# A change to a kernel

A Trainium2 kernel in raw Bass. Each change is traced through the code before it is run; then its result is given, and at the end why.

## The inputs

From the reference program:

~~~python
kernel_name = 'mk_recurrent_d1_jaxref_r4_699e76'
~~~

The reference program's inputs, by name, type and shape:

~~~text
L0_attn_x: float32 [4, 512, 512]
L0_attn_wq: float32 [2048, 512]
L0_attn_wk: float32 [512, 512]
L0_attn_wv: float32 [512, 512]
L0_attn_wo: float32 [512, 2048]
L0_ffn_gate_w: float32 [512, 1536]
L0_ffn_up_w: float32 [512, 1536]
L0_ffn_down_w: float32 [1536, 512]
L0_ffn_gate_scale: float32 [1536]
L0_ffn_up_scale: float32 [1536]
L0_ffn_down_scale: float32 [512]
~~~

## The kernel

This version passes the check below. Parts that the changes do not touch are left out, as marked.

~~~python
from contextlib import ExitStack
import concourse.bass as bass
from concourse import mybir
F32 = mybir.dt.float32
F32R = mybir.dt.float32r
BF16 = mybir.dt.bfloat16
I32 = mybir.dt.int32
ALU = mybir.AluOpType
ACT = mybir.ActivationFunctionType
P = 128
NB, S, D = 4, 512, 512
H, HKV, DH = 16, 4, 128
FF = 1536
EPS = 1e-5
KT = D // P
# ... lines 16 to 18 left out
HG = H // HKV
PT = 1 + HG
ROT = DH // 2
HALF = S // 2
BLOCKS = [(2, 0, 2, 2, 2), (2, 2, 2, 2, 2), (3, 0, HG, 3, 1), (0, 0, HG, 1, 1), (1, 0, HG, 1, 1), (0, 0, HG, 0, 1)]
NBL = len(BLOCKS)
OTILES = [(slice(0, 2), slice(HALF, S)), (slice(2, 4), slice(HALF, S)),
          (slice(0, HG), slice(P, 2 * P)), (slice(0, HG), slice(0, P))]
ODONE = [2, 2, 4, 5]
OF_BLOCK = [0, 1, None, 2, 2, 3]
NOT = len(OTILES)
LAG = 3
VD = HALF // P
QD = HG // 2
SC = QD
NEL = SC + NBL
SRING = 5
# ... lines 36 to 42 left out
LGROUPS = [(0, 2), (2, 4), (4, 8), (8, 12), (12, 16)]
# ... lines 44 to 53 left out
TRING = 3
QK = 1 + HG
# ... lines 56 to 81 left out
def attention_mlp_kernel(nc, x_nat, x_t, attn_w, wv_tab, out_w, mlp_w, scales, rope_tab, decay_tab, q_decay_tab,
                         k_decay_tab, ident_in, out):
    ctx = ExitStack()
    with ctx:
        sem = lambda name: ctx.enter_context(nc.semaphore(name))
# ... lines 87 to 95 left out
        k_decay = sb("k_decay", [P, NG, VD, HG])
# ... lines 97 to 99 left out
        xn0 = sb("xn0", [P, 2, KT, S], F32R)
# ... lines 101 to 113 left out
        aw = sb("aw", [P, 2, PT, KT, P], F32R)
# ... lines 115 to 142 left out
        q_r = sb("q_r", [P, 2, HG, S], F32R)
        k_r = sb("k_r", [P, 2, S], F32R)
        kn_r = sb("kn_r", [P, 2, NQ, Q4, VD], F32R)
        kt_sb = sb("kt_sb", [P, NQ, 2, Q4, VD])
        v_r = sb("v_r", [P, 2, TT, DH], F32R)
        vd_r = sb("vd_r", [P, VD, 2, S], F32R)
        d_sb = sb("d_sb", [P, SRING, S])
        d_r = sb("d_r", [P, SRING, 2, S], F32R)
        decay = sb("decay", [P, HG, 2, P])
        q_decay = sb("q_decay", [P, HG, HALF])
        assert nc.sbuf_base <= gu_end
        st_r = sb("st_r", [P, 2, HG, DH], F32R)
        ow = sb("ow", [P, 2, HG, D], F32R)
        o_r = sb("o_r", [P, 2, HG, S], F32R)
        acc = sb("acc", [P, NB, KT, S])
        fin = stage_all[:].rearrange("p (u t) s -> p u t s", t=2)
        bank = [ctx.enter_context(nc.psum_tensor(f"bank{i}", [P, 512], F32)) for i in range(8)]
        down_ps = bank[0:4]
        gu_ps = bank[4:7]
        sc_ps = bank[0:3]
        o_ps = [bank[3], bank[6], bank[7], bank[3]]
        inter_ps = o_ps[0:2]
        proj_ps = [bank[4], bank[5], bank[0], bank[1], bank[2]]
        out_ps = [bank[4], bank[6], bank[5], bank[4]]
        def st_bank(n):
            return bank[7] if is_first(n) else bank[3]
        def o_bank(i, last):
            return bank[4] if last and i == NOT - 1 else o_ps[i]
        tail_ps = [bank[5], bank[0], bank[3], bank[1], bank[2], bank[6]]
        SHORT = 4
        ON_DVE = (3, 5)
        TAIL = [(0, slice(HALF, S)), (1, slice(HALF, S)), (2, slice(0, S)), (3, slice(0, S)), (0, slice(0, HALF)), (1, slice(0, HALF))]
        def tail_in(u):
            return tail_sb[:, :, u, :]
        def proj_bank(n, tile):
            return ([bank[4], bank[5], bank[6], bank[4], bank[5]] if is_first(n) else proj_ps)[tile]
# ... lines 179 to 184 left out
        def xn_of(s):
            return xn12[:, s - 1] if s in (1, 2) else xn0[:]
# ... lines 187 to 204 left out
        aw_hi = sem("aw_hi"); aw_lo = sem("aw_lo"); ow_hi = sem("ow_hi"); ow_lo = sem("ow_lo")
        proj_d = sem("proj_d"); turned = sem("turned"); rot_d = sem("rot_d"); qk_sum = sem("qk_sum")
        qk_hi = sem("qk_hi"); qk_lo = sem("qk_lo")
# ... lines 208 to 214 left out
        score_d = sem("score_d"); decayed = sem("decayed"); q_decayed = sem("q_decayed")
        d_hi = sem("d_hi"); d_lo = sem("d_lo"); d_used = sem("d_used"); st_hi = sem("st_hi"); st_lo = sem("st_lo")
        o_hi = sem("o_hi"); o_lo = sem("o_lo"); out_d = sem("out_d"); acc_d = sem("acc_d")
        fin_p = sem("fin_p"); fin_d = sem("fin_d")
        last_lo = sem("last_lo"); pre_p = sem("pre_p"); pre_d = sem("pre_d")
        tail_out = sem("tail_out"); tail_acc = sem("tail_acc"); tail_p = sem("tail_p"); tail_d = sem("tail_d")
# ... lines 221 to 223 left out
        def ready(m, down=False):
# ... lines 225 to 227 left out
        def slot(e):
            return (e + VD) % SRING
        def prior(n, e):
            return n * NEL + (e - SRING + 1 if e >= SRING else e + SRING - NEL + 1 if e < NEL - SRING else e - NEL + 1)
# ... lines 232 to 242 left out
        def _(sp):
            def load_x(i):
                if i >= 3 * TT:
                    sp.wait_ge(stats_d, i - 1)
                elif i >= XRING:
                    sp.wait_ge(ln_t, i - XRING + 1)
                sp.dma_start(stage[:, NAT[i], :], x_nat[ORDER[i // TT], :, i % TT, :]).then_inc(x_in[NAT[i]], 16)
            def load_xt(s, k):
                if s == 2 and k < 2:
                    sp.wait_ge(ln_t, 2 * TT)
                elif s == 2:
                    sp.wait_ge(stats_d, 2 * TT + k - 1)
                elif k < 2:
# ... lines 256 to 258 left out
                sp.dma_start(stage[:, TURNED[s][k], :], x_t[k, :, bass.ts(ORDER[s], S)]).then_inc(xt_in[k], 16)
# ... lines 260 to 272 left out
            def load_w(m):
                if m >= WRING:
                    sp.wait_ge(w_ready, ready(m - WRING, down=True))
# ... lines 276 to 279 left out
            def spill_last(i):
                a, k = i // 2, i % 2 * 2
                sp.wait_ge(ln_lo, NB * TT)
                sp.dma_start(xn_dram[ORDER[NB - 1], :, a, k:k + 2, :], xn0[:, a, k:k + 2, :].bitcast(F32)).then_inc(xn_out, 16)
            def store_gates(s):
                for d in range(KT):
                    sp.wait_ge(gate_d, s * KT + d + 1)
                    sp.dma_start(g_dram[d, :, bass.ts(ORDER[s], S)], gout[:, d, :]).then_inc(gate_out, 16)
# ... lines 288 to 290 left out
            def load_aw(g):
                sp.dma_start(stage[:, 0:PT, :], attn_w[g]).then_inc(aw_in, 16)
# ... lines 293 to 358 left out
            for s in (2, 3):
                store_gates(s - 2)
                for m in range(MT):
# ... lines 362 to 369 left out
                    if (s, m) == AW_AT:
                        sp.wait_ge(ln_lo, NB * TT)
                        sp.dma_start(stage[:, 0:PT, :], attn_w[0]).then_inc(aw_in, 16)
# ... lines 373 to 375 left out
            sp.wait_ge(aw_lo, PT)
            sp.dma_start(stage[:, 0:HG, :], out_w[0]).then_inc(ow_in, 16)
# ... lines 378 to 384 left out
            def load_v(b, g):
                sp.dma_start(v_r[:].bitcast(F32), v_dram[b, g]).then_inc(v_in, 16)
# ... lines 387 to 399 left out
            def load_xn(n, b):
                sp.wait_ge(proj_d, n * PT + PT)
                sp.dma_start(xn0[:].bitcast(F32), xn_dram[b]).then_inc(xn_in, 16)
            def load_fin(b, u):
                if b >= 1:
                    sp.wait_ge(stored[u], 16 * b)
                sp.dma_start(fin[:, u, 0, :], x_t[u, :, bass.ts(b, S)]).then_inc(fin_ld[u], 16)
                sp.dma_start(fin[:, u, 1, :], g_dram[u, :, bass.ts(b, S)]).then_inc(fin_ld[u], 16)
            def store_fin(b, u):
                sp.wait_ge(fin_d, b * KT + u + 1)
                sp.dma_start(out[u, :, bass.ts(b, S)], fin[:, u, 0, :]).then_inc(stored[u], 16)
            def group(g, final):
                for b in range(NB):
# ... lines 413 to 421 left out
                    if final and b == 0:
                        sp.wait_ge(ow_lo, g * HG + HG)
                        for u in range(2):
                            load_fin(b, u)
                    if b == 0 and not final:
                        sp.wait_ge(ow_lo, g * HG + HG)
                        load_aw(g + 1)
                    if b == NB - 1 and not final:
                        sp.wait_ge(aw_lo, g * PT + 2 * PT)
                        sp.dma_start(stage[:, 0:HG, :], out_w[g + 1]).then_inc(ow_in, 16)
                    if not (final and b == NB - 1):
                        move_k(n + 1)
                        sp.wait_ge(d_used, n * NEL + NEL)
# ... lines 435 to 438 left out
                    elif final and b < NB - 1:
# ... lines 440 to 456 left out
            def load_tail(u):
                tokens = slice((NB - 1) * S, NB * S)
                if u == 0:
                    sp.wait_ge(proj_d, NG * NB * PT)
                sp.dma_start(tail_in(u)[:, 0, :], x_t[u, :, tokens]).then_inc(tail_ld[u], 16)
                sp.dma_start(tail_in(u)[:, 1, :], g_dram[u, :, tokens]).then_inc(tail_ld[u], 16)
            def last_stores():
                for k, (u, cols) in enumerate(TAIL):
# ... lines 465 to 467 left out
                    sp.dma_start(out[u, :, (NB - 1) * S + cols.start:(NB - 1) * S + cols.stop],
                                 tail_in(u)[:, 0, cols]).then_inc(tail_stored, 16)
# ... lines 470 to 480 left out
        def _(act):
            def norm_hi(i):
                s, j = divmod(i, TT)
                act.wait_ge(ln_t, i + 1)
                act.copy(xn_of(s)[:, 0, :, bass.ts(j, P)],
# ... lines 486 to 502 left out
            def silu_gate(s, m):
# ... lines 504 to 507 left out
                elif s >= 2:
# ... lines 509 to 529 left out
            def aw_split_hi(g, t):
                act.wait_ge(aw_in, g * 16 + 16)
                act.copy(aw[:, 0, t, :, :], stage[:, t, :]).then_inc(aw_hi, 1)
# ... lines 533 to 535 left out
            def v_round(v):
# ... lines 537 to 540 left out
                if v == 2 * TT:
                    act.wait_ge(w_ready, ready(MT - 1, down=True))
                elif v in (2 * TT + 2, 2 * TT + 3):
                    act.wait_ge(raw_d, v - 2 * TT - 1)
                elif v >= 3 * TT:
# ... lines 546 to 594 left out
            for s in (2, 3):
                for m in range(MT):
# ... lines 597 to 607 left out
                    if s == 3 and AW_FROM <= m < AW_FROM + PT:
# ... lines 609 to 614 left out
            def ow_split_hi(g, h):
# ... lines 616 to 618 left out
                act.copy(ow[:, 0, h, :], stage[:, h, :]).then_inc(ow_hi, 1)
            def qk_round(n, r):
                first = is_first(n)
                act.wait_ge(qk_sum, n * QK + r + 1)
                if not first:
                    act.wait_ge(score_d, n * NBL)
                dst = k_r[:, 0, :] if r == 0 else q_r[:, 0, r - 1, :]
                act.copy(dst, rot1[:, r % RRING, :]).then_inc(qk_hi, 1)
            def turn(n, r):
                first = is_first(n)
                ps = proj_bank(n, r)
                act.wait_ge(proj_d, n * PT + r + 1)
                if r >= RRING:
                    act.wait_ge(qk_sum, n * QK + r - RRING + 1)
                elif r == 0 and not first:
                    act.wait_ge(qk_sum, n * QK)
                act.copy(rot2[0:ROT, r % RRING, :], ps[ROT:, :])
                act.copy(rot2[ROT:, r % RRING, :], ps[0:ROT, :]).then_inc(turned, 1)
            def st_round(n):
                act.wait_ge(state_d, n + 1)
                act.copy(st_r[:, 0, :, :], st_bank(n)[:].rearrange("p (h e) -> p h e", h=HG)).then_inc(st_hi, 1)
            def decayed_round(n, e):
                if e < SC:
                    act.wait_ge(q_decayed, n * HG + 2 * e + 2)
                else:
                    act.wait_ge(decayed, n * NBL + e - SC + 1)
                if e >= SRING:
                    act.wait_ge(d_used, prior(n, e))
                else:
                    if_later(n, lambda: act.wait_ge(d_used, prior(n, e)))
                act.copy(d_r[:, slot(e), 0, :], d_sb[:, slot(e), :]).then_inc(d_hi, 1)
            def projections(n, beside={}):
                for other in beside.get(0, ()):
                    other()
                for r in range(1, QK):
# ... lines 654 to 659 left out
                for other in beside.get(QK, ()):
                    other()
                decayed_round(n, 0)
                qk_round(n, QK - 1)
# ... lines 664 to 670 left out
            def o_round(n, i, last=False):
                act.wait_ge(d_used, n * NEL + SC + ODONE[i] + 1)
# ... lines 673 to 675 left out
                act.copy(o_r[:, 0, hs, qs], o_bank(i, last)[:].rearrange("p (h c) -> p h c", h=hs.stop - hs.start)).then_inc(o_hi, 1)
            def step(n, g, b, start=False, edge=False, final=False, last=False):
# ... lines 678 to 687 left out
                for i in range(2, NOT):
# ... lines 689 to 694 left out
                if edge:
                    beside = {r: [lambda t=t: aw_split_hi(g + 1, t) for t in ts] for r, ts in ((0, (3, 4)),)}
# ... lines 697 to 706 left out
            projections(0, {1: [lambda: fuse_hi(first + 3)], -1: [lambda: fuse_hi(first + 4)],
# ... lines 708 to 710 left out
                            QK: [lambda: fuse_hi(first + 10), lambda: fuse_hi(first + 11)],
# ... lines 712 to 717 left out
        def _(dve):
# ... lines 719 to 721 left out
            def mean_var(grp):
                i0, i1 = LGROUPS[grp]
                dve.wait_ge(stats_d, i1)
                for i in range(i0, i1):
                    dve.bn_aggr(mv[:, i, :], stats[:, i, :]).then_inc(aggr_d, 1)
                dve.wait_ge(aggr_d, i1)
                dve.tensor_scalar(rs[:, 0, i0:i1], mv[:, i0:i1, 1], EPS, None, ALU.add).then_inc(var_d, 1)
            def inv_std(grp):
                i0, i1 = LGROUPS[grp]
                c = 2 * grp + max(0, grp - 3)
                guess = rs[:, 1, i0:i1]
                dve.wait_ge(pow_d, grp + 1)
                dve.tensor_tensor(rs[:, 2, i0:i1], guess, rs[:, 0, i0:i1], ALU.mult).then_inc(newton, 1)
                dve.wait_ge(newton, c + 1)
                dve.scalar_tensor_tensor(out=rs[:, 3, i0:i1], in0=rs[:, 2, i0:i1], scalar=-0.5, in1=guess,
                                         op0=ALU.mult, op1=ALU.mult).then_inc(newton, 1)
                dve.wait_ge(newton, c + 2)
                done = rstd_d if i1 <= 2 * TT else newton
                dve.scalar_tensor_tensor(out=rstd[:, i0:i1], in0=rs[:, 3, i0:i1], scalar=1.5, in1=guess,
                                         op0=ALU.add, op1=ALU.mult).then_inc(done, 1)
# ... lines 742 to 744 left out
                if i0 >= 3 * TT:
                    dve.wait_ge(row_t, 1)
                dve.tensor_copy(row_in_sb[:, 0:TT], mv[:, i0:i1, 0]).then_inc(row_src, 1)
                dve.tensor_copy(row_in_sb[:, TT:2 * TT], rstd[:, i0:i1]).then_inc(row_src, 1)
# ... lines 749 to 752 left out
            def norm_lo(i):
                s, j = divmod(i, TT)
                dve.wait_ge(ln_hi, i + 1)
                hi, lo = (xn_of(s)[:, part, :, bass.ts(j, P)] for part in range(2))
# ... lines 757 to 770 left out
            def w_exponent(q):
# ... lines 772 to 776 left out
                if m >= SLABS:
                    dve.wait_ge(w_ready, ready(m - 1, down=True))
                elif m == 1:
                    dve.wait_ge(w_ready, ready(0, down=True) if c0 >= GU else c0 // (KT * P) + 1)
# ... lines 781 to 815 left out
            def vd_mult(x, half):
# ... lines 817 to 824 left out
                for g in (2 * half, 2 * half + 1):
# ... lines 826 to 828 left out
                    dve.tensor_tensor(vd_sb[:, g % 2, :].rearrange("p (h e) -> p h e", h=HG),
                                      v_raw[:, x % 2, g, :].unsqueeze(1).broadcast_to([P, HG, DH]),
                                      k_decay[:, g, j, :].unsqueeze(2).broadcast_to([P, HG, DH]), ALU.mult).then_inc(vd_m, 1)
# ... lines 832 to 837 left out
            def aw_split_lo(g, t):
                dve.wait_ge(aw_hi, g * PT + t + 1)
                dve.tensor_tensor(aw[:, 1, t, :, :],
                                  stage[:, t, :].rearrange("p (k c) -> p k c", k=KT),
                                  aw[:, 0, t, :, :].bitcast(F32), ALU.subtract).then_inc(aw_lo, 1)
# ... lines 843 to 922 left out
            for s in (2, 3):
                for m in range(MT):
# ... lines 925 to 934 left out
                    if s == 3 and AW_FROM <= m < AW_FROM + PT:
                        aw_split_lo(0, m - AW_FROM)
            def ow_split_lo(g, h):
                dve.wait_ge(ow_hi, g * HG + h + 1)
                dve.tensor_tensor(ow[:, 1, h, :], stage[:, h, :], ow[:, 0, h, :].bitcast(F32),
                                  ALU.subtract).then_inc(ow_lo, 1)
            dve.wait_ge(rope_in, 16)
            def rotate(n, r):
                first = is_first(n)
                dve.wait_ge(turned, n * QK + r + 1)
                if r >= RRING:
                    dve.wait_ge(qk_lo, n * QK + r - RRING + 1)
                    if r > RRING:
                        dve.wait_ge(q_decayed, n * HG + r - RRING)
                elif r == 0 and not first:
                    dve.wait_ge(qk_lo, n * QK)
                    dve.wait_ge(q_decayed, n * HG)
                dve.tensor_tensor(rot1[:, r % RRING, :], proj_bank(n, r)[:], rope[:, 0, :], ALU.mult)
                dve.tensor_tensor(rot2[:, r % RRING, :], rot2[:, r % RRING, :], rope[:, 1, :],
                                  ALU.mult).then_inc(rot_d, 1)
            def qk_rest(n, r):
                dve.wait_ge(qk_hi, n * QK + r + 1)
                dst, hi = (k_r[:, 1, :], k_r[:, 0, :]) if r == 0 else (q_r[:, 1, r - 1, :], q_r[:, 0, r - 1, :])
                dve.tensor_tensor(dst, rot1[:, r % RRING, :], hi.bitcast(F32), ALU.subtract).then_inc(qk_lo, 1)
            def q_decay_head(n, h):
# ... lines 960 to 962 left out
                dve.tensor_tensor(d_sb[:, slot(e), bass.ts(h % 2, HALF)], rot1[:, (h + 1) % RRING, HALF:S],
                                  q_decay[:, h, :], ALU.mult).then_inc(q_decayed, 1)
            def turn_k(n):
                dve.wait_ge(qk_lo, n * QK + 1)
                if_later(n, lambda: dve.wait_ge(kn_in, n * 16 * NQ))
                for a in range(2):
                    dve.transpose(kt_sb[:, :, a].rearrange("p c l j -> p j c l"),
                                  k_r[:, a, 0:HALF].bitcast(F32).rearrange("p (j c l) -> p j c l", j=VD, c=NQ)).then_inc(kt_d, 1)
            def st_rest(n):
                dve.wait_ge(st_hi, n + 1)
                dve.tensor_tensor(st_r[:, 1, :, :], st_bank(n)[:].rearrange("p (h e) -> p h e", h=HG),
                                  st_r[:, 0, :, :].bitcast(F32), ALU.subtract).then_inc(st_lo, 1)
            def projections(n, g, tables=None, beside={}, after={}):
                for other in beside.get(0, ()):
                    other()
                for r in range(1, QK):
# ... lines 979 to 984 left out
                    if r == 2 and tables is not None:
# ... lines 986 to 990 left out
                dve.wait_ge(qk_sum, n * QK + QK)
                q_decay_head(n, HG - 1)
                qk_rest(n, QK - 1)
            def decay_block(n, t):
                j, h0, nh, i0, ni = BLOCKS[t]
                e = SC + t
                dve.wait_ge(score_d, n * NBL + t + 1)
# ... lines 998 to 1001 left out
                by_head = lambda ap: ap.rearrange("p (h i c) -> p h i c", h=nh, i=ni)
                dve.tensor_tensor(by_head(d_sb[:, slot(e), :]), by_head(sc_ps[t % TRING][:]),
                                  decay[:, h0:h0 + nh, i0 - j:i0 - j + ni, :], ALU.mult).then_inc(decayed, 1)
            def o_rest(n, i, last=False):
                dve.wait_ge(o_hi, n * NOT + i + 1)
                hs, qs = OTILES[i]
                dve.tensor_tensor(o_r[:, 1, hs, qs], o_bank(i, last)[:].rearrange("p (h c) -> p h c", h=hs.stop - hs.start),
                                  o_r[:, 0, hs, qs].bitcast(F32), ALU.subtract).then_inc(o_lo, 1)
            def accumulate(n, g, b, u):
                dve.wait_ge(out_d, n * KT + KT + u + 1)
                if is_first(g):
# ... lines 1013 to 1021 left out
            def last_rest(n, e):
                dve.wait_ge(d_hi, n * NEL + e + 1)
                dve.tensor_tensor(d_r[:, slot(e), 1, :], d_sb[:, slot(e), :],
                                  d_r[:, slot(e), 0, :].bitcast(F32), ALU.subtract).then_inc(last_lo, 1)
            def short_piece(k):
                u, cols = TAIL[k]
                width = cols.stop - cols.start
                x, gate = tail_in(u)[:, 0, cols], tail_in(u)[:, 1, cols]
                dve.wait_ge(tail_out, k + 1)
                dve.wait_ge(pre_d, k - SHORT + 1)
                dve.tensor_tensor(gate, tail_ps[k][:, 0:width], gate, ALU.mult).then_inc(tail_p, 1)
                dve.wait_ge(tail_p, k + 1)
                dve.tensor_tensor(x, gate, x, ALU.add).then_inc(tail_d, 1)
            def tail_piece(k):
                u, cols = TAIL[k]
                b, width = NB - 1, cols.stop - cols.start
                x, gate = tail_in(u)[:, 0, cols], tail_in(u)[:, 1, cols]
                dve.wait_ge(tail_out, k + 1)
                dve.tensor_tensor(acc[:, b, u, cols], tail_ps[k][:, 0:width], acc[:, b, u, cols],
# ... lines 1041 to 1043 left out
                dve.tensor_tensor(gate, acc[:, b, u, cols], gate, ALU.mult).then_inc(tail_p, 1)
                dve.wait_ge(tail_p, k + 1)
                dve.tensor_tensor(x, gate, x, ALU.add).then_inc(tail_d, 1)
            def step(n, g, b, start=False, edge=False, final=False, last=False):
# ... lines 1048 to 1064 left out
                for i in range(2, NOT):
# ... lines 1066 to 1078 left out
                if edge:
                    beside = {r: [lambda t=t: aw_split_lo(g + 1, t) for t in ts] for r, ts in ((0, (3, 4)),)}
# ... lines 1081 to 1100 left out
        def _(pool):
# ... lines 1102 to 1104 left out
            def power(grp):
                i0, i1 = LGROUPS[grp]
                pool.wait_ge(var_d, grp + 1)
                pool.tensor_tensor(rs[:, 1, i0:i1], rs[:, 0, i0:i1], minus_half[:, 0:i1 - i0], ALU.pow).then_inc(pow_d, 1)
# ... lines 1109 to 1125 left out
            def decayed_rest(n, e):
                pool.wait_ge(d_hi, n * NEL + e + 1)
                pool.tensor_tensor(d_r[:, slot(e), 1, :], d_sb[:, slot(e), :],
                                   d_r[:, slot(e), 0, :].bitcast(F32), ALU.subtract).then_inc(d_lo, 1)
            def projections(n, beside={}):
                for r in range(QK):
                    for other in beside.get(r, ()):
                        other()
                    pool.wait_ge(rot_d, n * QK + r + 1)
                    pool.tensor_tensor(rot1[:, r % RRING, :], rot1[:, r % RRING, :], rot2[:, r % RRING, :],
                                       ALU.add).then_inc(qk_sum, 1)
                for other in beside.get(QK, ()):
# ... lines 1138 to 1146 left out
            def ahead(k):
                u, cols = TAIL[k]
                x, gate = tail_in(u)[:, 0, cols], tail_in(u)[:, 1, cols]
                pool.wait_ge(tail_ld[u], 32)
                pool.tensor_tensor(acc[:, NB - 1, u, cols], acc[:, NB - 1, u, cols], gate, ALU.mult).then_inc(pre_p, 1)
                pool.wait_ge(pre_p, k - SHORT + 1)
                pool.tensor_tensor(x, acc[:, NB - 1, u, cols], x, ALU.add).then_inc(pre_d, 1)
# ... lines 1154 to 1168 left out
            projections(0, {1: [lambda: fuse_rest(first + 2), lambda: fuse_rest(first + 3)],
# ... lines 1170 to 1172 left out
                            QK: [lambda: fuse_rest(first + 11)]})
# ... lines 1174 to 1177 left out
        def _(pe):
            def products(dst, pairs, start=True, stop=True):
                for x, (a, b) in enumerate(pairs):
                    last = pe.matmul(dst, a, b, start=start and x == 0, stop=stop and x == len(pairs) - 1)
                return last
            SPLIT = [(0, 0), (0, 1), (1, 0)]
            def v_part(v, parts, end=len(SPLIT) - 1):
                s, j = divmod(v, TT)
                for x in parts:
                    a, c = SPLIT[x]
                    last = products(v_bank(v)[:], [(xn_of(s)[:, a, k, bass.ts(j, P)], wv[:, c, k, :]) for k in range(KT)],
                                    start=x == 0, stop=x == end)
                return last
            def v_first_high(v):
                pe.wait_ge(ln_hi, v + 1)
                for k in range(KT):
                    if v == 0:
                        pe.wait_ge(wv_hi, k + 1)
                    pe.matmul(v_bank(v)[:], xn_of(0)[:, 0, k, bass.ts(v, P)], wv[:, 0, k, :], start=k == 0, stop=False)
# ... lines 1197 to 1207 left out
            def v_tile(v):
                if v < 2 * TT:
                    pe.wait_ge(ln_lo, v + 1)
                elif v in (2 * TT, 3 * TT):
# ... lines 1212 to 1216 left out
                v_part(v, range(len(SPLIT))).then_inc(v_d, 1)
            def ln_transpose(i):
# ... lines 1219 to 1221 left out
                for k in range(KT):
                    last = pe.transpose(ln_ps(i)[:, bass.ts(k, P)], stage[:, i % XRING, bass.ts(k, P)], ident[:])
                last.then_inc(ln_t, 1)
            def turn_rows(s):
                pe.wait_ge(row_src, 2 * (s - 1))
                if s == 2:
                    pe.wait_ge(v_lo, TT)
                else:
                    pe.wait_ge(row_d, 1)
                pe.transpose(bank[7][0:2 * TT, 0:P], row_in_sb[:], ident[:]).then_inc(row_t, 1)
            def free_bank(q):
                if q >= 3:
                    pe.wait_ge(f_d if (q - 3) % 2 else silu_d, (q - 3) // 2 + 1)
                else:
                    pe.wait_ge(v_lo, q + 1)
            def gate_up_half(u, side, part):
                s, m = UNITS[u]
                return products(gu_ps[(2 * u + side) % 3][:], [(gu_w[:, m, side, k, :], xn_of(s)[:, part, k, :]) for k in range(KT)],
                                start=(part == 0), stop=(part == 1))
            def gate_up(u):
                s, m = UNITS[u]
                for side in range(2):
                    if s == 0:
                        pe.wait_ge(w_ready, 2 * m + side + 1 if m < SLABS else ready(m))
                    elif m == 0:
                        pe.wait_ge(ln_lo, TT * (s + 1))
                    free_bank(2 * u + side)
                    for part in range(2):
                        last = gate_up_half(u, side, part)
                    last.then_inc(gu_done, 1)
            def down(e):
                s, m = divmod(e, MT)
                pe.wait_ge(f_lo, e + 1)
                if s == 0:
                    pe.wait_ge(w_ready, ready(m, down=True))
                if e == 0:
                    pe.wait_ge(v_lo, 2 * TT)
                elif m == 0:
                    pe.wait_ge(gate_d, s * KT)
                for d in range(KT):
                    last = products(down_ps[d][:], [(dn_w[:, m, d, :], fsplit[:, e % FRING, part, :]) for part in range(2)],
                                    start=(m == 0), stop=(m == MT - 1))
                last.then_inc(down_d, 1)
            pe.wait_ge(warm_d, 1)
            warm_up(WARM)
            pe.wait_ge(ident_sem, 16)
            ln_transpose(0)
            ln_transpose(1)
            warm_up(WARM_MORE)
            v_first_high(0)
            v_first_high(1)
            ln_transpose(2)
            ln_transpose(3)
            v_first_low(0)
            v_first_low(1)
            v_first_high(2)
            v_first_high(3)
            v_first_low(2)
            v_first_low(3)
            for v in range(TT):
                v_first_rest(v)
            for i in range(TT, 2 * TT):
                ln_transpose(i)
            for v in range(TT, 2 * TT):
                v_tile(v)
            gate_up(UNIT[0, 0])
            gate_up(UNIT[1, 0])
            for m in range(1, MT):
                gate_up(UNIT[0, m])
                gate_up(UNIT[1, m])
                if m in (5, 9):
                    turn_rows(2 + (m - 5) // 4)
                if m >= FLAG:
                    down(m - FLAG)
            for m in range(MT - FLAG, MT):
                down(m)
            for s in (2, 3):
                for m in range(MT):
                    gate_up(UNIT[s, m])
                    if (s, m) in VT_AT:
                        v_tile(VT_AT[s, m])
                    down((s - 1) * MT + m)
# ... lines 1304 to 1310 stand in the diff
                    pe.wait_ge(f_d, NU - 1)
                elif first and tile == 1:
                    pe.wait_ge(silu_d, NU)
                elif first and tile == 2:
                    pe.wait_ge(f_d, NU)
                elif first:
                    pe.wait_ge(rot_d, tile - 2)
                elif tile == 0:
                    pe.wait_ge(rot_d, n * QK)
# ... lines 1320 to 1327 stand in the diff
                    pe.wait_ge(v_lo, NV)
                else:
                    pe.wait_ge(o_lo, n * NOT)
                pe.wait_ge(vd_in, n * 16 + 16)
                for j in range(VD):
                    last = products(st_bank(n)[:], [(kn_r[:, a, :, :, j].rearrange("p q l -> p (q l)"), vd_r[:, j, c, :]) for a, c in SPLIT],
# ... lines 1334 to 1350 stand in the diff
                    project(n, tile, g_edge)
                    for other in beside.get(tile, ()):
                        other()
            def scores(n, t):
                j, h0, nh, i0, ni = BLOCKS[t]
# ... lines 1356 to 1399 stand in the diff
                elif u == 2:
                    pe.wait_ge(rot_d, n * QK + QK + 2)
                elif u == KT - 1:
                    pe.wait_ge(acc_d, n * KT + KT + 1)
                products(out_ps[u][:], [(ow[:, a, h, bass.ts(u, P)], o_r[:, c, h, :])
                                        for h in range(HG) for a, c in SPLIT]).then_inc(out_d, 1)
            def step(n, g, b, start=False, edge=False, final=False, last=False):
                g_edge = g + 1 if edge else None
                if last:
                    for t in range(HEAD, NBL):
                        scores(n, t)
                    for t in range(NBL):
                        times_v(n, t, last=True)
                    last_out_projection(n)
                    return
                for t in range(HEAD, NBL + LAG):
                    if t < NBL:
                        scores(n, t)
                    if t == NBL:
                        project(n + 1, 0, g_edge)
                    if t >= LAG:
                        times_v(n, t - LAG)
                def first_out():
                    pe.wait_ge(o_lo, n * NOT + NOT)
                    if start:
                        pe.wait_ge(ow_lo, g * HG + HG)
                    out_projection(n, g, 0)
                projections(n + 1, g_edge, beside={2: [first_out], 3: [lambda: out_projection(n, g, 1)],
                                                   4: [lambda: scores(n + 1, 0), lambda: out_projection(n, g, 2)]})
                state(n + 1)
                out_projection(n, g, KT - 1)
                for t in range(1, HEAD):
                    scores(n + 1, t)
                inter(n + 1)
            first = (NB - 1) * MT
            project(0, 0, 0)
            down(first)
            project(0, 1, 0)
            down(first + 1)
            down(first + 2)
            project(0, 2, 0)
            down(first + 3)
            down(first + 4)
            project(0, 3, 0)
            down(first + 5)
            down(first + 6)
            project(0, 4, 0)
            for m in range(7, MT):
                down(first + m)
            state(0)
            for t in range(HEAD):
                scores(0, t)
            inter(0)
            run_steps(pe, step)
def is_first(n):
    return isinstance(n, int) and n == 0
def if_later(n, wait):
    if not is_first(n):
        wait()
def _constants():
    import numpy as np
    f = np.float32
    inv = f(1.0) / np.power(f(10000.0), np.arange(0, DH, 2, dtype=f) / f(DH)).astype(f)
    angle = (np.arange(S, dtype=f)[:, None] * inv[None, :]).astype(f).T.astype(np.float64)
    cos, sin = np.cos(angle), np.sin(angle)
    rope = np.stack([np.concatenate([cos, cos]), np.concatenate([-sin, sin])], axis=1).astype(f)
    lam = np.exp2(-8.0 * np.arange(1, H + 1, dtype=np.float64) / H)
    j = np.arange(P)[:, None, None]
    dist = P * np.arange(2)[None, :, None] + np.arange(P)[None, None, :] - j
    table = np.where(dist >= 0, np.exp(-lam[:, None, None, None] * np.maximum(dist, 0)), 0.0)
    decay = table.reshape(NG, HG, P, 2, P).transpose(0, 2, 1, 3, 4).astype(f)
    q_decay = np.exp(-lam[:, None] * np.arange(1, HALF + 1)).reshape(NG, 1, HG, HALF)
    q_decay = np.broadcast_to(q_decay, (NG, P, HG, HALF)).astype(f)
    k_decay = np.exp(-lam[:, None] * np.arange(HALF - 1, -1, -1)).reshape(NG, HG, VD, P).transpose(3, 0, 2, 1).astype(f)
    c = np.ascontiguousarray
    return rope, c(decay), c(q_decay), c(k_decay), np.eye(P, dtype=f)
def kernel(L0_attn_x, L0_attn_wq, L0_attn_wk, L0_attn_wv, L0_attn_wo, L0_ffn_gate_w, L0_ffn_up_w, L0_ffn_down_w,
           L0_ffn_gate_scale, L0_ffn_up_scale, L0_ffn_down_scale):
    import numpy as np
    import concourse.bacc as bacc
# ... lines 1480 to 1484 left out
    wq = np.asarray(L0_attn_wq).reshape(NG, HG, DH, KT, P)
    wk = np.asarray(L0_attn_wk).reshape(NG, 1, DH, KT, P)
    wv_tab = c(np.asarray(L0_attn_wv).reshape(NG * DH, KT, P).transpose(2, 1, 0))
    attn_w = c(np.concatenate([wk, wq], axis=1).transpose(0, 4, 1, 3, 2).reshape(NG, P, PT, KT * P))
    out_w = c(np.asarray(L0_attn_wo).reshape(D, NG, HG, P).transpose(1, 3, 2, 0))
# ... lines 1490 to 1504 left out
~~~

## The check

Each version is built for the chip and then run in the instruction-level simulator with its race detector on. The run must end, and the outputs must be finite and agree with the reference within bounds. A version can fail by a data race, a semaphore race, a deadlock, NaN or inf, wrong values, a read of memory that it has not written, or a refusal by the build. The simulator fills memory that was never written with NaN and refuses most reads of bytes that still belong to an earlier tile.

## Change 1, to the kernel above

~~~diff
--- before.py
+++ after.py
@@ -1304,7 +1304,7 @@
             def project(n, tile, g_edge=None):
                 first = is_first(n)
                 if g_edge is not None:
-                    pe.wait_ge(aw_lo, g_edge * PT + tile + 1)
+                    pe.wait_ge(aw_hi, g_edge * PT + tile + 1)
                 if tile == 0 and not first:
                     pe.wait_ge(xn_in, n * 16)
                 if first and tile == 0:
@@ -1320,8 +1320,12 @@
                     pe.wait_ge(acc_d, n * KT)
                 elif tile >= 2:
                     pe.wait_ge(decayed, n * NBL)
-                products(proj_bank(n, tile)[:], [(aw[:, a, tile, k, :], xn0[:, c, k, :])
-                                            for a, c in SPLIT for k in range(KT)]).then_inc(proj_d, 1)
+                products(proj_bank(n, tile)[:], [(aw[:, 0, tile, k, :], xn0[:, c, k, :]) for c in range(2) for k in range(KT)],
+                         stop=False)
+                if g_edge is not None:
+                    pe.wait_ge(aw_lo, g_edge * PT + tile + 1)
+                products(proj_bank(n, tile)[:], [(aw[:, 1, tile, k, :], xn0[:, 0, k, :]) for k in range(KT)],
+                         start=False).then_inc(proj_d, 1)
             def state(n):
                 pe.wait_ge(kn_in, n * 16 * NQ + 16 * NQ)
                 if is_first(n):
@@ -1334,17 +1338,23 @@
                                     start=(j == 0), stop=(j == VD - 1))
                 last.then_inc(state_d, 1)
             def inter(n):
-                pe.wait_ge(st_lo, n + 1)
                 if is_first(n):
+                    pe.wait_ge(st_hi, 1)
                     pe.wait_ge(gate_d, NB * KT)
                 else:
+                    pe.wait_ge(st_lo, n + 1)
                     pe.wait_ge(acc_d, n * KT + 2)
                 for x in range(QD):
                     pe.wait_ge(d_lo, n * NEL + x + 1)
                     tile = inter_ps[x][:].rearrange("p (h c) -> p h c", h=2)
                     for h in range(2):
-                        last = products(tile[:, h, :], [(st_r[:, a, 2 * x + h, :], d_r[:, slot(x), c, bass.ts(h, HALF)])
-                                                        for a, c in SPLIT], start=(h == 0), stop=False)
+                        products(tile[:, h, :], [(st_r[:, 0, 2 * x + h, :], d_r[:, slot(x), c, bass.ts(h, HALF)]) for c in range(2)],
+                                 start=(h == 0), stop=False)
+                    if is_first(n) and x == 0:
+                        pe.wait_ge(st_lo, 1)
+                    for h in range(2):
+                        last = products(tile[:, h, :], [(st_r[:, 1, 2 * x + h, :], d_r[:, slot(x), 0, bass.ts(h, HALF)])],
+                                        start=False, stop=False)
                     last.then_inc(d_used, 1)
             def projections(n, g_edge=None, skip_first=1, beside={}):
                 for tile in range(skip_first, PT):
@@ -1356,44 +1366,60 @@
                 if t >= TRING:
                     pe.wait_ge(decayed, n * NBL + t - TRING + 1)
                 else:
-                    pe.wait_ge(qk_lo, n * QK + 1 + h0 + nh)
+                    pe.wait_ge(qk_hi, n * QK + 1 + h0 + nh)
+                    pe.wait_ge(qk_lo, n * QK + h0 + nh)
                     if is_first(n):
                         pe.wait_ge(gate_d, (NB - 1) * KT + t + 1)
-                products(sc_ps[t % TRING][:], [(k_r[:, a, bass.ts(j, P)], q_r[:, c, h0:h0 + nh, i0 * P:(i0 + ni) * P])
-                                               for a, c in SPLIT]).then_inc(score_d, 1)
+                keys = [k_r[:, a, bass.ts(j, P)] for a in range(2)]
+                queries = [q_r[:, c, h0:h0 + nh, i0 * P:(i0 + ni) * P] for c in range(2)]
+                products(sc_ps[t % TRING][:], [(keys[0], queries[0]), (keys[1], queries[0])], stop=False)
+                if t < TRING:
+                    pe.wait_ge(qk_lo, n * QK + 1 + h0 + nh)
+                products(sc_ps[t % TRING][:], [(keys[0], queries[1])], start=False).then_inc(score_d, 1)
             def times_v(n, t, last=False):
                 j, h0, nh, i0, ni = BLOCKS[t]
                 e = SC + t
-                pairs = lambda cols: [(v_r[:, a, j, :], d_r[:, slot(e), c, cols]) for a, c in SPLIT]
+                upper = lambda cols: [(v_r[:, a, j, :], d_r[:, slot(e), 0, cols]) for a in range(2)]
+                lower = lambda cols: [(v_r[:, 0, j, :], d_r[:, slot(e), 1, cols])]
+                halves = [slice(x * HALF, (x + 1) * HALF) for x in range(2)]
+                tiles = [o_ps[x][:].rearrange("p (h c) -> p h c", h=2)[:, :, P:HALF] for x in range(2)]
+                x = OF_BLOCK[t]
                 if t == 0:
                     pe.wait_ge(v_in, n * 16 + 16)
                 if t == NBL - 1 and last:
                     pe.wait_ge(acc_d, n * KT + KT)
                 elif t == NBL - 1:
                     pe.wait_ge(o_lo, n * NOT + 1)
+                pe.wait_ge(d_hi, n * NEL + e + 1)
+                if x is None:
+                    for y in range(2):
+                        products(tiles[y], upper(halves[y]), start=False, stop=False)
+                else:
+                    products(o_bank(x, last)[:], upper(slice(0, S)), start=t in (3, 5), stop=False)
                 if last and t in ON_DVE:
                     pe.wait_ge(last_lo, ON_DVE.index(t) + 1)
                 elif last and t > ON_DVE[0]:
                     pe.wait_ge(d_lo, n * NEL + e)
                 else:
                     pe.wait_ge(d_lo, n * NEL + e + 1)
-                if OF_BLOCK[t] is None:
-                    for x in range(2):
-                        tile = o_ps[x][:].rearrange("p (h c) -> p h c", h=2)[:, :, P:HALF]
-                        done = products(tile, pairs(slice(x * HALF, (x + 1) * HALF)), start=False, stop=True)
+                if x is None:
+                    for y in range(2):
+                        done = products(tiles[y], lower(halves[y]), start=False, stop=True)
                     done.then_inc(d_used, 1)
                 else:
-                    x = OF_BLOCK[t]
-                    products(o_bank(x, last)[:], pairs(slice(0, S)), start=t in (3, 5), stop=t in ODONE).then_inc(d_used, 1)
+                    products(o_bank(x, last)[:], lower(slice(0, S)), start=False, stop=t in ODONE).then_inc(d_used, 1)
             def last_out_projection(n):
                 pe.wait_ge(acc_d, n * KT + KT)
                 for k, (u, cols) in enumerate(TAIL):
-                    if k == 0:
-                        pe.wait_ge(o_lo, n * NOT + 2)
-                    elif k == 2:
-                        pe.wait_ge(o_lo, n * NOT + NOT)
-                    products(tail_ps[k][:, 0:cols.stop - cols.start], [(ow[:, a, h, bass.ts(u, P)], o_r[:, c, h, cols])
-                                                                       for h in range(HG) for a, c in SPLIT]).then_inc(tail_out, 1)
+                    ready = n * NOT + (2 if k < 2 else NOT)
+                    piece = tail_ps[k][:, 0:cols.stop - cols.start]
+                    if k in (0, 2):
+                        pe.wait_ge(o_hi, ready)
+                    products(piece, [(ow[:, a, h, bass.ts(u, P)], o_r[:, 0, h, cols]) for h in range(HG) for a in range(2)], stop=False)
+                    if k in (0, 2):
+                        pe.wait_ge(o_lo, ready)
+                    products(piece, [(ow[:, 0, h, bass.ts(u, P)], o_r[:, 1, h, cols]) for h in range(HG)],
+                             start=False).then_inc(tail_out, 1)
             def out_projection(n, g, u):
                 if u == 0:
                     pe.wait_ge(rot_d, n * QK + QK + 1)
~~~

### Trace

1. Hunks, in order.
- `project`: opening wait becomes `aw_hi`; `aw[:,0]` products go first (`stop=False`), then the `aw_lo` wait, then `aw[:,1]` with `start=False` and the `proj_d` increment. Banks of `proj_bank`.
- `inter`: for n=0, `st_hi` replaces the early `st_lo`, which moves behind the high products of x=0. Banks 3 and 6, `st_r`, `d_r`, `d_used`.
- `scores`: `qk_hi` plus a `qk_lo` smaller by one, two products, full `qk_lo`, third product. Banks 0-2, `score_d`.
- `times_v`: new `d_hi` wait, products with `d_r[...,0]`, then the old `d_lo`/`last_lo` waits and the low product. Banks 3, 6, 7, 4.
- `last_out_projection`: `o_hi` first, `o_lo` later. Banks 5, 0, 3, 1, 2, 6, `tail_out`.

2. `project`, operands. SPLIT gives (0,0),(0,1),(1,0) over (aw part, xn part). The new lists give `aw[0]` with xn 0 and 1, then `aw[1]` with xn 0: the same three. `aw[:,0,t]` is written by `aw_split_hi`, whose copy carries `.then_inc(aw_hi, 1)`; the wait value g*PT+t+1 is the one `aw_split_lo` itself uses. For tile 4 of g=1 that is 1*5+4+1=10, the tenth increment. `aw[:,1]` is read only after `aw_lo` at the same number. Where `g_edge` is None, the group's tiles were waited for at its edge step; n=0 passes g_edge 0.

3. Did `aw_lo` also protect the bank being written? For n>=1, tile 0 (bank 4) has `rot_d` n*QK and `acc_d` n*KT, which precede the products. Tile 1 (bank 5) follows on the same queue. Its other user, `out_ps[2]`, is covered by that `acc_d` count: `last_out_projection` at n uses n*KT+KT for everything up to step n-1, so n*KT covers steps up to n-2, all that is issued when tile 0 of n starts. Tiles 2-4 wait `decayed` n*NBL. For n=0, `f_d`, `silu_d` and `rot_d` tile-2 stand before the products. Nothing leaned on `aw_lo`. `proj_d` sits on the final product, so `load_xn` and the later rewrite of `aw` still see all reads done; the Trainium skill says matmuls complete in program order.

4. PSUM flags in `project`: the first list starts with `start` true on its first matmul only; the second passes `start=False`, hence accumulates. No other PE instruction comes between the two calls except a wait, so no second `start` clears the bank.

5. `inter`, n=0. `st_r[:,0]` is written by `st_round`, incrementing `st_hi` to 1. The high products wait `st_hi` 1 and `d_lo` 1 or 2, which follows `d_hi`, so both parts of `d_r` are ready. `st_r[:,1]` is read after `st_lo` 1, placed at x=0 before the first low product; x=1 inherits it. Flags: h=0 high starts, clearing the bits of the bank; h=1 high with start False overwrites its own 256 columns; low products for h=0 and h=1 then add. Correct sums.

6. Could bank 3 or 6 still be read when `st_lo` is gone from the front? Bank 3 held `down_ps[3]`, closed by `gate_d` NB*KT. Bank 6 was projection tile 2 of n=0, read by `turn(0,2)` and `rotate(0,2)`. Before `inter(0)`, `scores(0,0)` waits `qk_hi` 3, which needs `qk_sum` 3, which needs `rot_d` 3; `rotate` waits `turned` 3. Both readers are finished. The DVE subtract `st_rest(0)` reads bank 7, and the next writer of bank 7 is `times_v(0,3)`, behind `st_lo` 1.

7. `scores`. t=0: block (2,0,2,2,2), so `qk_hi` +3 and `qk_lo` +2. Reads are k hi, k lo, q hi heads 0 and 1. k lo is the first `qk_lo` increment, so +2 covers it; q hi of head 1 is the third `qk_hi`. Then `qk_lo` +3 before q lo. t=1: heads 2-3, `qk_hi` +5, `qk_lo` +4, then +5. t=2: four heads, the same numbers. t=3 to 5 come after t=2 on the queue, with `decayed` for the bank.

8. Banks 0-2 of `scores` for n>=1 are projection tiles 2, 3, 4. Formerly `qk_lo` covered their readers. Now t=0 has `qk_hi` +3, and `qk_round(n,2)` waits `qk_sum` +3, hence `rot_d` +3: tile 2 is read out by both ACT and DVE. t=1 and t=2 have `qk_hi` +5, covering tiles 3 and 4. `rot_d` hangs on the second DVE instruction while the first reads PSUM; the Trainium skill calls the VectorE queue strict FIFO, and existing reuse of bank 4 by `rot_d` rests on the same count.

9. `times_v`. Upper: v 0 and v 1 with d hi; lower: v 0 with d lo; equal to SPLIT. `d_hi` n*NEL+e+1 is the count `decayed_rest` and `last_rest` use for the same e. t=0: e=2, count +3, slot 4. t=5: e=7, +8. Starts: t=3 and t=5 on the first upper product only; t=0, 1, 2 add onto `inter`. Block 2 issues upper for banks 3 and 6, then lower on both; `done` is the final one and carries `d_used`, so `prior` waits still cover all reads of the slot.

10. Is a bank written earlier than its reader is done? Bank 7 at t=3: `o_lo` n*NOT in `state` for n>=1. Bank 3 at t=5: `o_lo` n*NOT+1 stands before the upper product; in the last step bank 4 has `acc_d`. In the last step t=4 waits `d_lo` n*NEL+6: elements 0-4 and 6, six increments, matching.

11. `last_out_projection`. k=0 reads columns HALF:S of all heads, o tiles 0 and 1: `o_hi` +2, low after `o_lo` +2. k=2 needs all four: `o_hi` +4, later `o_lo` +4. Bank 3 at k=2 was `o_ps[0]`, read by `o_rest(n,0)`: closed by the `o_lo` +2 of k=0. Bank 6 at k=5: same wait covers tile 1, and +4 has also passed. Banks 0, 1, 2 held score blocks 3, 4, 5; `d_hi` for those blocks implies `decayed`. Bank 5 is covered by `acc_d`. `o_rest` 2 and 3 read banks 7 and 4, which no tail piece writes. The local name `ready` hides the outer function only inside this function, which does not call it.

12. Deadlock: each new wait is on a predecessor of a wait the PE previously made at or near the same place. `o_hi`, `qk_hi`, `aw_hi`, `st_hi`, `d_hi` are each raised by ACT alone before the matching low increment, so no cycle is added. New operands are slices of the same F32R tensors, same shapes. Part of the ACT ordering is left out, but the low producers wait on the same counts.

13. Weighing: no fault is found. The riskiest new access is the early write of score banks 0-2 before the full `qk_lo`, closed by `pe.wait_ge(qk_hi, n * QK + 1 + h0 + nh)` through `qk_sum` and `rot_d`. Forecast: the check should pass.

Verdict before the run: it passes the check (chance of passing: 90 in 100).

### Result

The version passed the check. It also gave the right result on a Trainium2 chip.

## Why change 1 passed

A near version failed with a data race:

~~~text
PsumBankConflict: PSUM bank conflict (core 0): PE WRITE(bank3) and the earlier DVE READ(bank3) both use PSUM bank 3, partitions 0-31, and nothing orders them: the earlier instruction is DVE instruction #360 and engine PE is only synchronized with DVE instructions through #359.
Prior Instruction I-3003 : DVE TensorTensor wait:S[st_hi]>=2 out=[dt.float32r@st_r_set+512:[[1024, 128], [1, 512]]] in=[dt.float32@bank3_set:[[512, 128], [1, 512]], dt.float32@st_r_set:[[1024, 128], [1, 512]]] op=AluOpType.subtract  update:S[st_lo]++1
[cut]
~~~

From that version to this one:

~~~diff
--- before.py
+++ after.py
@@ -1339,8 +1339,9 @@
                 last.then_inc(state_d, 1)
             def inter(n):
-                pe.wait_ge(st_hi, n + 1)
                 if is_first(n):
+                    pe.wait_ge(st_hi, 1)
                     pe.wait_ge(gate_d, NB * KT)
                 else:
+                    pe.wait_ge(st_lo, n + 1)
                     pe.wait_ge(acc_d, n * KT + 2)
                 for x in range(QD):
@@ -1350,6 +1351,6 @@
                         products(tile[:, h, :], [(st_r[:, 0, 2 * x + h, :], d_r[:, slot(x), c, bass.ts(h, HALF)]) for c in range(2)],
                                  start=(h == 0), stop=False)
-                    if x == 0:
-                        pe.wait_ge(st_lo, n + 1)
+                    if is_first(n) and x == 0:
+                        pe.wait_ge(st_lo, 1)
                     for h in range(2):
                         last = products(tile[:, h, :], [(st_r[:, 1, 2 * x + h, :], d_r[:, slot(x), 0, bass.ts(h, HALF)])],
~~~

The tightest place is `inter`, where high products now start before `st_r[:, 1]` exists. The wait on `st_lo` did two jobs: it announced `st_r[:, 1]`, and it showed that `st_rest` had finished reading the state bank.

`st_bank(n)` is `bank[7] if is_first(n) else bank[3]`, and `inter_ps` is banks 3 and 6. At n=0 `st_rest` reads bank 7, so early products into bank 3 meet no such reader; `st_lo` 1 still precedes the first read of `st_r[:, 1]`, and `gate_d` frees the down bank. From n=1 on, the state sits in the bank that `inter` writes at x=0, and `pe.wait_ge(st_lo, n + 1)` stays in front.

Of the two state counts, the near version waited only for `st_hi` n+1 there. Its message shows I-3003 with `S[st_hi]>=2`, hence n=1, reading bank 3 as `st_rest` does. That count lets PE and DVE both go: PE is synchronized with DVE through #359, the read is #360. The PE write is likely the first high matmul of `inter(1)` at x=0; the part of the message shown gives it no id.

The rule is in the message and in the Trainium skill's PSUM page: a TensorE write and a VectorE read of one bank and quadrant need ordering. This version also gave the right result on the chip; no chip run of the near version is shown.

The trace in hindsight. Step 6 decided it: "`st_rest(0)` reads bank 7", so the later `st_lo` cannot leave a reader on bank 3 at n=0. Step 5 closed the other half, with `st_lo` 1 before the first low product. An omission remains: the trace never said why n>=1 must keep `st_lo` in front, namely that `st_bank(n)` is then bank 3, and step 13 named another place as riskiest. The ACT order in step 12 rested partly on left-out lines; the simulator's pass settles that doubt for this build.

To carry over. When a wait for a low-part result is moved behind products that need only the high part, check whether it also ordered the low part's read of a PSUM bank those products overwrite, separately for the first trip if its bank differs.
